# GRU over a sequence, then top-2 mixture-of-experts feed-forward with residual

A Trainium2 kernel in Tile, and a series of changes to it. Each change is traced through the code, then its result is given.

The kernel runs a 256-step GRU for 8 sequences in 16 blocks of 16 steps, keeping the state in `h` and the gates in two PSUM banks that `open_gates` seeds from projected inputs. Between steps it draws work from `queue`: input projections, routing in `choose` and `give_rows`, and feed-forward units, whose `up`, `turn` and `down` stages `feed` puts into the queue. For blocks 0 to 14, grouped in three windows of five, `send_rows` scatters token states into a DRAM buffer sorted by expert, tile units gather 128 rows with their expert's weights, scatter the results back, and `collect` adds the two weighted rows of each token to the stored sum. The last block runs every expert densely with `comb_of` weights. The body is entered under `tc.manual_schedule()`, and Tile supplies the semaphores and slots.

## The reference

~~~python
import numpy as np
import jax
import jax.numpy as jnp
def _softmax(x, axis=-1):
    return jax.nn.softmax(x, axis=axis)
def _gelu(x):
    return jax.nn.gelu(x, approximate=True)
def _silu(x):
    return jax.nn.silu(x)
def _sigmoid(x):
    return jax.nn.sigmoid(x)
def _layernorm(x, axis=-1, eps=1e-05):
    m = jnp.mean(x, axis=axis, keepdims=True)
    v = jnp.var(x, axis=axis, keepdims=True)
    return (x - m) / jnp.sqrt(v + eps)
def _scatter_add(tgt, idx, src, axis=0):
    return tgt.at[idx].add(src)
def _segment_sum(src, seg, n):
    return jax.ops.segment_sum(src, seg, n)
kernel_name = 'mk_adaln_ffn_d1_seqx_r4_c4f3bc'
def setup_inputs(seed: int=0):
    np.random.seed(seed)
    _w = jnp.asarray
    def _rec_inputs():
        import jax
        import jax.numpy as jnp
        _rk = jax.random.key(seed)
        x = -1.394e-06 + 0.9999 * jax.random.normal(jax.random.fold_in(_rk, 1), (8, 256, 512), jnp.float32)
        _lenS = 256 - jax.random.randint(jax.random.fold_in(_rk, 7), (8,), 0, max(1, 256 // 4) + 1, jnp.int32)
        _lenS2 = 256 - jax.random.randint(jax.random.fold_in(_rk, 8), (8,), 0, max(1, 256 // 4) + 1, jnp.int32)
        cond_2048 = -0.00499425 + 1.0058 * jax.random.normal(jax.random.fold_in(_rk, 11), (8, 512), jnp.float32)
        return (x, cond_2048)
    x, cond_2048 = _rec_inputs()
    def _L0_cond_setup():
        import jax, jax.numpy as jnp
        import numpy as np
        B, T, D = (16, 128, 512)
        key = jax.random.key(seed)
        k0, k1, k2, k3 = jax.random.split(key, 4)
        scale = 1.0 / np.sqrt(D)
        return {'initial_state': jax.random.normal(k0, (B, D), jnp.float32), 'inputs': jax.random.normal(k1, (B, T, D), jnp.float32), 'W_ih': jax.random.normal(k2, (D, 3 * D), jnp.float32) * scale, 'W_hh': jax.random.normal(k3, (D, 3 * D), jnp.float32) * scale, 'b_ih': jnp.zeros((3 * D,), jnp.float32), 'b_hh': jnp.zeros((3 * D,), jnp.float32)}
    _L0_cond_all = _L0_cond_setup()
    _L0_cond_in = {k: v for k, v in _L0_cond_all.items() if k in ('W_ih', 'W_hh', 'b_ih', 'b_hh')}
    del _L0_cond_all
    def _L0_ffn_setup():
        import jax, jax.numpy as jnp
        import numpy as np
        H = 512
        E = 8
        TOPK = 2
        I_MOE = 256
        I_SH = 1024
        def _silu_and_mul(gu):
            g, u = jnp.split(gu, 2, axis=-1)
            return jax.nn.silu(g) * u
        key = jax.random.key(seed)
        ks = jax.random.split(key, 6)
        s = lambda *sh: 1.0 / np.sqrt(sh[-2])
        hidden_states = jax.random.normal(ks[0], (2, 256, H), dtype=jnp.float32)
        w_gate = jax.random.normal(ks[1], (H, E), dtype=jnp.float32) * (1.0 / np.sqrt(H))
        w_gate_up = jax.random.normal(ks[2], (E, H, 2 * I_MOE), dtype=jnp.float32) * (1.0 / np.sqrt(H))
        w_down = jax.random.normal(ks[3], (E, I_MOE, H), dtype=jnp.float32) * (1.0 / np.sqrt(I_MOE))
        w_sh_gate_up = jax.random.normal(ks[4], (H, 2 * I_SH), dtype=jnp.float32) * (1.0 / np.sqrt(H))
        w_sh_down = jax.random.normal(ks[5], (I_SH, H), dtype=jnp.float32) * (1.0 / np.sqrt(I_SH))
        return {'hidden_states': hidden_states, 'w_gate': w_gate, 'w_gate_up': w_gate_up, 'w_down': w_down, 'w_sh_gate_up': w_sh_gate_up, 'w_sh_down': w_sh_down}
    _L0_ffn_all = _L0_ffn_setup()
    _L0_ffn_in = {k: v for k, v in _L0_ffn_all.items() if k in ('w_gate', 'w_gate_up', 'w_down', 'w_sh_gate_up', 'w_sh_down')}
    del _L0_ffn_all
    return {'x': x, 'cond_2048': cond_2048, 'L0_cond_W_ih': _L0_cond_in['W_ih'], 'L0_cond_W_hh': _L0_cond_in['W_hh'], 'L0_cond_b_ih': _L0_cond_in['b_ih'], 'L0_cond_b_hh': _L0_cond_in['b_hh'], 'L0_ffn_w_gate': _L0_ffn_in['w_gate'], 'L0_ffn_w_gate_up': _L0_ffn_in['w_gate_up'], 'L0_ffn_w_down': _L0_ffn_in['w_down'], 'L0_ffn_w_sh_gate_up': _L0_ffn_in['w_sh_gate_up'], 'L0_ffn_w_sh_down': _L0_ffn_in['w_sh_down']}
def reference(x, cond_2048, L0_cond_W_ih, L0_cond_W_hh, L0_cond_b_ih, L0_cond_b_hh, L0_ffn_w_gate, L0_ffn_w_gate_up, L0_ffn_w_down, L0_ffn_w_sh_gate_up, L0_ffn_w_sh_down):
    import jax
    import jax.numpy as jnp
    def _L0_cond_ref(initial_state, inputs, W_ih, W_hh, b_ih, b_hh):
        import jax, jax.numpy as jnp
        import numpy as np
        B, T, D = (16, 128, 512)
        def cell(h, x):
            gi = x @ W_ih + b_ih
            gh = h @ W_hh + b_hh
            i_r, i_z, i_n = jnp.split(gi, 3, axis=-1)
            h_r, h_z, h_n = jnp.split(gh, 3, axis=-1)
            r = jax.nn.sigmoid(i_r + h_r)
            z = jax.nn.sigmoid(i_z + h_z)
            n = jnp.tanh(i_n + r * h_n)
            h_new = (1.0 - z) * n + z * h
            return (h_new, h_new)
        xs = jnp.swapaxes(inputs, 0, 1)
        _, hs = jax.lax.scan(cell, initial_state, xs)
        return jnp.swapaxes(hs, 0, 1)
    def _L0_ffn_ref(hidden_states, w_gate, w_gate_up, w_down, w_sh_gate_up, w_sh_down):
        import jax, jax.numpy as jnp
        import numpy as np
        H = 512
        E = 8
        TOPK = 2
        I_MOE = 256
        I_SH = 1024
        def _silu_and_mul(gu):
            g, u = jnp.split(gu, 2, axis=-1)
            return jax.nn.silu(g) * u
        orig_shape = hidden_states.shape
        x = hidden_states.reshape(-1, orig_shape[-1])
        router_logits = x @ w_gate
        probs = jax.nn.softmax(router_logits, axis=-1)
        topk_w, topk_ids = jax.lax.top_k(probs, TOPK)
        topk_w = topk_w / jnp.sum(topk_w, axis=-1, keepdims=True)
        combine = jnp.sum(topk_w[..., None] * jax.nn.one_hot(topk_ids, E, dtype=x.dtype), axis=1)
        gu = jnp.einsum('th,ehf->etf', x, w_gate_up)
        act = _silu_and_mul(gu)
        eo = jnp.einsum('eti,eih->eth', act, w_down)
        routed = jnp.einsum('te,eth->th', combine, eo)
        shared = _silu_and_mul(x @ w_sh_gate_up) @ w_sh_down
        return (routed + shared).reshape(orig_shape)
    x = x + _L0_ffn_ref(_L0_cond_ref(cond_2048, x, L0_cond_W_ih, L0_cond_W_hh, L0_cond_b_ih, L0_cond_b_hh), L0_ffn_w_gate, L0_ffn_w_gate_up, L0_ffn_w_down, L0_ffn_w_sh_gate_up, L0_ffn_w_sh_down)
    return x
_drawn_inputs = setup_inputs
def setup_inputs(seed=0):
    import zlib
    import numpy as np
    out = dict(_drawn_inputs(seed))
    spreads = {'L0_cond_b_ih': (0.0, 0.1), 'L0_cond_b_hh': (0.0, 0.339)}
    factors = {}
    for name, (base, spread) in spreads.items():
        noise = np.random.default_rng([zlib.crc32(name.encode()), seed]).standard_normal(out[name].shape)
        drawn = base * np.exp(spread * noise) if base else spread * noise
        out[name] = jnp.asarray(drawn.astype(out[name].dtype))
    for name, factor in factors.items():
        out[name] = (out[name] * factor).astype(out[name].dtype)
    return out
~~~

## The kernel

This version passes the check below.

~~~python
from collections import deque
from contextlib import ExitStack
import concourse.bass as bass
import concourse.tile as tile
from concourse import mybir
from concourse.masks import make_identity, make_upper_triangular
from concourse._compat import with_exitstack
F32 = mybir.dt.float32
I32 = mybir.dt.int32
AF = mybir.ActivationFunctionType
ALU = mybir.AluOpType
AX = mybir.AxisListType
PSUM = bass.MemoryType.PSUM
P = 128
TS = 16
SC = 4
NS = 2
WINDOWS = (5, 5, 5)
@with_exitstack
def kernel_body(
    ctx: ExitStack,
    tc: tile.TileContext,
    x: bass.AP,
    h0: bass.AP,
    w_ih: bass.AP,
    w_hh: bass.AP,
    b_ih: bass.AP,
    b_hh: bass.AP,
    w_gate: bass.AP,
    w_gate_up: bass.AP,
    w_down: bass.AP,
    w_sh_gate_up: bass.AP,
    w_sh_down: bass.AP,
    out: bass.AP,
):
    nc = tc.nc
    B, T, D = x.shape
    G3 = w_ih.shape[1]
    E = w_gate.shape[1]
    IM = w_down.shape[1]
    ISH = w_sh_down.shape[0]
    NQ = D // P
    NB = T // TS
    NSH = ISH // IM
    NF = IM // P
    assert B * TS == P and D == 512 and G3 == 3 * D and IM == 256 and ISH % IM == 0
    ends = [sum(WINDOWS[: w + 1]) for w in range(len(WINDOWS))]
    assert ends[-1] < NB
    WT = max(WINDOWS) * P
    NT = (2 * WT - E) // P + E
    NM = WT // P
    n_tiles = [(2 * w * P - E) // P + E for w in WINDOWS]
    def window_of(k):
        return next((w for w, e in enumerate(ends) if k < e), None)
    const = ctx.enter_context(tc.tile_pool(name="const", bufs=1))
    wts = ctx.enter_context(tc.tile_pool(name="wts", bufs=1))
    up_pool = ctx.enter_context(tc.tile_pool(name="up", bufs=2))
    down_pool = ctx.enter_context(tc.tile_pool(name="down", bufs=3))
    xpool = ctx.enter_context(tc.tile_pool(name="xpool", bufs=5))
    one = ctx.enter_context(tc.tile_pool(name="one", bufs=1))
    state = ctx.enter_context(tc.tile_pool(name="state", bufs=1))
    two = ctx.enter_context(tc.tile_pool(name="two", bufs=2))
    three = ctx.enter_context(tc.tile_pool(name="three", bufs=3))
    kept = ctx.enter_context(tc.tile_pool(name="kept", bufs=2 * max(WINDOWS) + 2))
    dram = ctx.enter_context(tc.tile_pool(name="dram", bufs=1, space=bass.MemoryType.DRAM))
    ps_gru = ctx.enter_context(tc.tile_pool(name="ps_gru", bufs=1, space=PSUM))
    ps_mm = ctx.enter_context(tc.tile_pool(name="ps_mm", bufs=3, space=PSUM))
    ps_t = ctx.enter_context(tc.tile_pool(name="ps_t", bufs=2, space=PSUM))
    ps_o = ctx.enter_context(tc.tile_pool(name="ps_o", bufs=1, space=PSUM))
    ctx.enter_context(tc.manual_schedule())
    x_tiles = {}
    def load_x(k):
        xt = xpool.tile([P, D], F32, tag="x", name=f"x_{k}")
        for b in range(B):
            nc.sync.dma_start(xt[b * TS : (b + 1) * TS, :], x[b, k * TS : (k + 1) * TS, :])
        x_tiles[k] = xt
    load_x(0)
    wih = wts.tile([P, NQ, G3], F32, name="wih")
    for g in range(3):
        nc.sync.dma_start(
            wih[:, :, g * D : (g + 1) * D],
            w_ih[:, g * D : (g + 1) * D].rearrange("(q p) n -> p q n", p=P),
        )
    bias = const.tile([P, G3], F32, name="bias")
    nc.gpsimd.dma_start(bias, b_ih.partition_broadcast(P))
    bias_h = up_pool.tile([P, G3], F32, tag="wu", name="bias_h")
    nc.gpsimd.dma_start(bias_h, b_hh.partition_broadcast(P))
    h = state.tile([P, NQ, 32], F32, name="h")
    nc.vector.memset(h, 0.0)
    h0v = h0.rearrange("b (q j i) -> b j q i", q=NQ, j=4)
    for j in range(4):
        nc.gpsimd.dma_start(h[32 * j : 32 * j + B], h0v[:, j])
    whh = wts.tile([P, NQ, G3], F32, name="whh")
    for q in range(NQ):
        nc.sync.dma_start(whh[:, q, :], w_hh[q * P : (q + 1) * P, :])
    load_x(1)
    wg = wts.tile([P, NQ, E], F32, name="wg")
    wsu = [wts.tile([P, NQ, 2, IM], F32, name=f"wsu_{c}") for c in range(NSH)]
    wsd = [wts.tile([P, NF, D], F32, name=f"wsd_{c}") for c in range(NSH)]
    def load_shared():
        nc.sync.dma_start(wg, w_gate.rearrange("(q p) e -> p q e", p=P))
        up = w_sh_gate_up.rearrange("(q p) (two c f) -> p q two c f", p=P, two=2, f=IM)
        down = w_sh_down.rearrange("(c f p) n -> c p f n", p=P, f=NF)
        for c in range(NSH):
            for two_i in range(2):
                nc.sync.dma_start(wsu[c][:, :, two_i, :], up[:, :, two_i, c, :])
            nc.sync.dma_start(wsd[c], down[c])
    ident = const.tile([P, P], F32, name="ident")
    make_identity(nc, ident)
    tri = const.tile([P, P], F32, name="tri")
    make_upper_triangular(nc, tri, val=1.0, diag=False)
    ones = const.tile([P, P], F32, name="ones")
    nc.gpsimd.memset(ones, 1.0)
    before = const.tile([P, E, E], F32, name="before")
    upto = const.tile([P, E, E], F32, name="upto")
    nc.gpsimd.memset(before, 0.0)
    nc.gpsimd.memset(upto, 0.0)
    for e in range(E):
        if e:
            nc.gpsimd.memset(before[:, e, 0:e], 1.0)
        nc.gpsimd.memset(upto[:, e, 0 : e + 1], 1.0)
    def counting(name, step, n, channel=0):
        i = const.tile([P, n], I32, name=f"{name}_i")
        nc.gpsimd.iota(i, [[step, n]], base=0, channel_multiplier=channel)
        f = const.tile([P, n], F32, name=name)
        nc.vector.tensor_copy(f, i)
        return f
    part = counting("part", 0, 1, channel=1)
    first_row = counting("first_row", WT, E)
    tile_no = counting("tile_no", 1, NT)
    tile_row = counting("tile_row", P, NT)
    full = counting("full", P, NM)
    seeds = [const.tile([P, SC, 4 * P], F32, name=f"seeds_{i}") for i in range(NS)]
    for sd in seeds:
        nc.gpsimd.memset(sd, 0.0)
    gi = const.tile([P, 4, 4, P], F32, name="gi")
    gi_dram = [dram.tile([P, 4, 4 * P], F32, name=f"gid_{i}") for i in range(2)]
    nc.vector.tensor_tensor(
        bias[:, 0 : 2 * D], bias[:, 0 : 2 * D], bias_h[:, 0 : 2 * D], ALU.add
    )
    nc.vector.tensor_copy(
        gi[:, :, 2, :].rearrange("p j (q i) -> p j q i", i=32),
        bias_h[:, 2 * D : G3].rearrange("p (q j i) -> p j q i", j=4, i=32),
    )
    rows = [dram.tile([E * WT + P, D], F32, name=f"rows_{i}") for i in range(2)]
    none = up_pool.tile([P, NQ * D], F32, tag="wu", name="none")
    nc.gpsimd.memset(none, 0.0)
    for r in rows:
        nc.scalar.dma_start(
            r[0 : E * WT, :].rearrange("(p n r) d -> p n (r d)", p=P, r=NQ),
            none.unsqueeze(1).broadcast_to([P, E * WT // (P * NQ), NQ * D]),
        )
        nc.scalar.dma_start(r[E * WT :, :], none[:, 0:D])
    banks = [ps_gru.tile([P, 4 * P], F32, name=f"gates_{i}") for i in range(2)]
    for ps in banks:
        nc.tensor.matmul(
            ps[:, 0 : 3 * P], seeds[0][:, 0, 0:P], bias[:, 0 : 3 * P], start=True, stop=True
        )
    xT_of = {}
    def transpose_x(k):
        ps = ps_t.tile([P, NQ, P], F32, tag="tp", name=f"xTp_{k}")
        for q in range(NQ):
            nc.tensor.transpose(ps[:, q, :], x_tiles[k][:, q * P : (q + 1) * P], ident)
        xT = two.tile([P, NQ, P], F32, tag="xT", name=f"xT_{k}", bufs=1)
        nc.scalar.copy(xT, ps)
        xT_of[k] = xT
    def project(k, g):
        box = {}
        def piece(q):
            if q == 0:
                box["ps"] = ps_mm.tile([P, D], F32, tag="mm", name=f"gip_{k}_{g}")
            ps = box["ps"]
            nc.tensor.matmul(
                ps,
                xT_of[k][:, q, :],
                wih[:, q, g * D : (g + 1) * D],
                start=(q == 0),
                stop=(q == NQ - 1),
            )
            if q < NQ - 1:
                return
            nc.vector.tensor_tensor(
                gi[:, :, (0, 1, 3)[g], :].rearrange("p j (q i) -> p j q i", i=32),
                ps.rearrange("p (q j i) -> p j q i", j=4, i=32),
                bias[:, g * D : (g + 1) * D].rearrange("p (q j i) -> p j q i", j=4, i=32),
                ALU.add,
            )
            if g == 2:
                nc.sync.dma_start(
                    gi_dram[k % 2].rearrange("p j n -> p (j n)"),
                    gi.rearrange("p j a n -> p (j a n)"),
                )
                projected.add(k)
        return [(MM, lambda q=q: piece(q)) for q in range(NQ)]
    projected = set()
    def load_seeds(c):
        k, o = divmod(c * SC, TS)
        assert k in projected
        src = gi_dram[k % 2].rearrange("(b t) j n -> b j t n", t=TS)
        for j in range(4):
            nc.sync.dma_start(seeds[c % NS][32 * j : 32 * j + B], src[:, j, o : o + SC, :])
    def open_gates(n):
        c, t = divmod(n, SC)
        nc.scalar.copy(banks[n % 2][:, 0 : 3 * P], seeds[c % NS][:, t, 0 : 3 * P])
    hT_of = {}
    def transpose_state(n):
        hT = three.tile([P, NQ, 32], F32, tag="hT", name=f"hT_{n}")
        nc.vector.transpose(hT.rearrange("p q b -> p (q b)"), h.rearrange("p q i -> p (q i)"))
        hT_of[n] = hT
    whh_v = whh.rearrange("p q (a j i) -> p q a j i", j=4, i=32)
    hc_of = {}
    def step(n):
        k, t = divmod(n, TS)
        c, ts = divmod(n, SC)
        ps = banks[n % 2]
        hT = hT_of.pop(n)
        for q in range(NQ):
            for j in range(4):
                nc.tensor.matmul(
                    ps[32 * j : 32 * (j + 1), 0 : 3 * P].rearrange("p (a i) -> p a i", i=32),
                    hT[:, q, :],
                    whh_v[:, q, :, j, :],
                    start=False,
                    stop=(q == NQ - 1),
                    skip_group_check=True,
                )
        hf = h.rearrange("p q i -> p (q i)")
        rz = state.tile([P, 2 * P], F32, tag="rz", name=f"rz_{n}")
        nc.scalar.activation(rz, ps[:, 0 : 2 * P], AF.Sigmoid)
        nt = state.tile([P, P], F32, tag="nt", name=f"nt_{n}")
        nc.vector.tensor_tensor(nt, ps[:, 2 * P : 3 * P], rz[:, 0:P], ALU.mult)
        nc.vector.tensor_tensor(nt, seeds[c % NS][:, ts, 3 * P : 4 * P], nt, ALU.add)
        nn = state.tile([P, P], F32, tag="nn", name=f"nn_{n}")
        nc.scalar.activation(nn, nt, AF.Tanh)
        if n + 1 < T:
            open_gates(n + 1)
        omz = state.tile([P, P], F32, tag="omz", name=f"omz_{n}")
        nc.vector.tensor_scalar(omz, rz[:, P : 2 * P], -1.0, 1.0, ALU.mult, ALU.add)
        zh = state.tile([P, P], F32, tag="zh", name=f"zh_{n}")
        nc.vector.tensor_tensor(zh, rz[:, P : 2 * P], hf, ALU.mult)
        nc.vector.tensor_tensor(nn, omz, nn, ALU.mult)
        nc.vector.tensor_tensor(hf, nn, zh, ALU.add)
        transpose_state(n + 1)
        if t == 0:
            hc_of[k] = two.tile([P, NQ, P], F32, tag="hc", name=f"hc_{k}")
        nc.gpsimd.tensor_copy(
            hc_of[k].rearrange("p q (b t) -> p q b t", t=TS)[:, :, :, t],
            hT_of[n + 1][:, :, 0:B],
        )
    MM, TR = 0.86, 0.12
    chosen, weight_of, comb_of, slots_of, count_of, rows_of = {}, {}, {}, {}, {}, {}
    def choose(k):
        hc = hc_of[k]
        ps = ps_mm.tile([P, E], F32, tag="mm", name=f"lgp_{k}")
        for q in range(NQ):
            nc.tensor.matmul(ps, hc[:, q, :], wg[:, q, :], start=(q == 0), stop=(q == NQ - 1))
        lg = two.tile([P, E], F32, tag="lg", name=f"lg_{k}")
        nc.scalar.copy(lg, ps)
        of_j = lg.unsqueeze(1).broadcast_to([P, E, E])
        of_e = lg.unsqueeze(2).broadcast_to([P, E, E])
        gt = two.tile([P, E, E], F32, tag="gt", name=f"gt_{k}", bufs=1)
        eq = two.tile([P, E, E], F32, tag="eq", name=f"eq_{k}", bufs=1)
        nc.vector.tensor_tensor(gt, of_j, of_e, ALU.is_gt)
        nc.vector.tensor_tensor(eq, of_j, of_e, ALU.is_equal)
        nc.vector.tensor_tensor(eq, eq, before, ALU.mult)
        nc.vector.tensor_tensor(gt, gt, eq, ALU.add)
        rank = two.tile([P, E], F32, tag="rank", name=f"rank_{k}")
        nc.vector.tensor_reduce(rank, gt, AX.X, ALU.add)
        ch = two.tile([P, 2, E], F32, tag="ch", name=f"ch_{k}")
        for i in range(2):
            nc.vector.tensor_scalar(ch[:, i, :], rank, float(i), None, ALU.is_equal)
        chosen[k] = ch
        gap8 = two.tile([P, E], F32, tag="gap8", name=f"gap8_{k}")
        nc.vector.tensor_tensor(gap8, ch[:, 0, :], ch[:, 1, :], ALU.subtract)
        nc.vector.tensor_tensor(gap8, gap8, lg, ALU.mult)
        gap = two.tile([P, 1], F32, tag="gap", name=f"gap_{k}")
        nc.vector.tensor_reduce(gap, gap8, AX.X, ALU.add)
        w2 = kept.tile([P, 2], F32, tag="w2", name=f"w2_{k}")
        nc.scalar.activation(w2[:, 0:1], gap, AF.Sigmoid)
        nc.scalar.activation(w2[:, 1:2], gap, AF.Sigmoid, scale=-1.0)
        weight_of[k] = w2
    def combine_weights(k):
        ch, w2 = chosen.pop(k), weight_of.pop(k)
        comb = two.tile([P, E], F32, tag="comb", name=f"comb_{k}", bufs=1)
        nc.vector.tensor_scalar(comb, ch[:, 0, :], w2[:, 0:1], None, ALU.mult)
        nc.vector.scalar_tensor_tensor(comb, ch[:, 1, :], w2[:, 1:2], comb, ALU.mult, ALU.add)
        comb_of[k] = comb
    def give_rows(k):
        w = window_of(k)
        ch = chosen.pop(k)
        any_ = two.tile([P, E], F32, tag="any", name=f"any_{k}")
        nc.vector.tensor_tensor(any_, ch[:, 0, :], ch[:, 1, :], ALU.add)
        new = w not in count_of
        if new:
            count_of[w] = two.tile([P, E], F32, tag="count", name=f"count_{w}")
            rows_of[w] = rows[w % 2]
        ps = ps_mm.tile([P, E], F32, tag="mm", name=f"posp_{k}")
        nc.tensor.matmul(ps, tri, any_, start=True, stop=new)
        if not new:
            nc.tensor.matmul(ps, ones, count_of[w], start=False, stop=True)
        row = two.tile([P, E], F32, tag="row", name=f"row_{k}")
        nc.vector.tensor_tensor(row, ps, first_row, ALU.add)
        nc.vector.tensor_tensor(ch, ch, row.unsqueeze(1).broadcast_to([P, 2, E]), ALU.mult)
        slf = two.tile([P, 2], F32, tag="slf", name=f"slf_{k}")
        nc.vector.tensor_reduce(slf, ch, AX.X, ALU.add)
        sl = kept.tile([P, 2], I32, tag="sl", name=f"sl_{k}")
        nc.vector.tensor_copy(sl, slf)
        slots_of[k] = sl
        if new:
            nc.vector.tensor_copy(count_of[w], any_)
        else:
            nc.vector.tensor_tensor(count_of[w], count_of[w], any_, ALU.add)
    def send_rows(k):
        hc = hc_of[k]
        ps = ps_t.tile([P, D], F32, tag="tp", name=f"hrp_{k}")
        for q in range(NQ):
            nc.tensor.transpose(ps[:, q * P : (q + 1) * P], hc[:, q, :], ident)
        hr = one.tile([P, NQ, P], F32, tag="hr", name=f"hr_{k}")
        nc.scalar.copy(hr, ps.rearrange("t (p q) -> t q p", q=NQ))
        for i in range(2):
            nc.gpsimd.indirect_dma_start(
                out=rows_of[window_of(k)][:, :],
                out_offset=bass.IndirectOffsetOnAxis(ap=slots_of[k][:, i : i + 1], axis=0),
                in_=hr.rearrange("t q p -> t (q p)"),
                in_offset=None,
            )
    index_of = {}
    def lay_tiles(w):
        ps = ps_mm.tile([P, E], F32, tag="mm", name=f"cntp_{w}")
        nc.tensor.matmul(ps, ones, count_of[w], start=True, stop=True)
        more = two.tile([P, E, NM], F32, tag="more", name=f"more_{w}", bufs=1)
        cnt = two.tile([P, E], F32, tag="cnt", name=f"cnt_{w}", bufs=1)
        nc.vector.tensor_copy(cnt, ps)
        nc.vector.tensor_tensor(
            more,
            cnt.unsqueeze(2).broadcast_to([P, E, NM]),
            full.unsqueeze(1).broadcast_to([P, E, NM]),
            ALU.is_gt,
        )
        nt = two.tile([P, E], F32, tag="nte", name=f"nte_{w}", bufs=1)
        nc.vector.tensor_reduce(nt, more, AX.X, ALU.add)
        ee = two.tile([P, E, E], F32, tag="ee", name=f"ee_{w}", bufs=1)
        nc.vector.tensor_tensor(ee, upto, nt.unsqueeze(1).broadcast_to([P, E, E]), ALU.mult)
        cum = two.tile([P, E], F32, tag="cum", name=f"cum_{w}", bufs=1)
        nc.vector.tensor_reduce(cum, ee, AX.X, ALU.add)
        past = two.tile([P, NT, E], F32, tag="past", name=f"past_{w}", bufs=1)
        nc.vector.tensor_tensor(
            past,
            cum.unsqueeze(1).broadcast_to([P, NT, E]),
            tile_no.unsqueeze(2).broadcast_to([P, NT, E]),
            ALU.is_le,
        )
        ex = two.tile([P, NT], F32, tag="ex", name=f"ex_{w}", bufs=1)
        nc.vector.tensor_reduce(ex, past, AX.X, ALU.add)
        nc.vector.tensor_tensor(past, past, nt.unsqueeze(1).broadcast_to([P, NT, E]), ALU.mult)
        rw = two.tile([P, NT], F32, tag="rw", name=f"rw_{w}", bufs=1)
        nc.vector.tensor_reduce(rw, past, AX.X, ALU.add)
        nc.vector.scalar_tensor_tensor(rw, rw, -float(P), tile_row, ALU.mult, ALU.add)
        nc.vector.scalar_tensor_tensor(rw, ex, float(WT), rw, ALU.mult, ALU.add)
        nc.vector.tensor_scalar(rw, rw, float(E * WT), part, ALU.min, ALU.add)
        nc.vector.tensor_scalar(ex, ex, float(E - 1), float(P), ALU.min, ALU.mult)
        nc.vector.tensor_scalar(ex, ex, part, None, ALU.add)
        ix = two.tile([P, 2, NT], I32, tag="ix", name=f"ix_{w}")
        nc.vector.tensor_copy(ix[:, 0, :], rw)
        nc.vector.tensor_copy(ix[:, 1, :], ex)
        index_of[w] = ix
    rows_up = w_gate_up.rearrange("e (p q) n -> (e p) (q n)", q=NQ)
    rows_down = w_down.rearrange("e (p f) n -> (e p) (f n)", f=NF)
    po_of = {}
    def gated(ps, act, box, weight=None):
        nc.scalar.activation(act, ps[:, 0:IM], AF.Sigmoid)
        if weight is None:
            nc.vector.tensor_tensor(act, ps[:, 0:IM], act, ALU.mult)
        else:
            nc.vector.scalar_tensor_tensor(act, ps[:, 0:IM], weight, act, ALU.mult, ALU.mult)
        if box.get("turned"):
            final = three.tile([P, IM], F32, tag="act2", name="act2", bufs=2)
            nc.vector.tensor_tensor(
                final.rearrange("t (f p) -> t p f", f=NF),
                ps[:, IM : 2 * IM].rearrange("t (p f) -> t p f", f=NF),
                act.rearrange("t (p f) -> t p f", f=NF),
                ALU.mult,
            )
            box["act"] = final
        else:
            nc.vector.tensor_tensor(act, ps[:, IM : 2 * IM], act, ALU.mult)
            box["act"] = act
    def unit(name, box, lhs, w_up, w_down_, weight, done, before_=None):
        def up(q):
            if q == 0:
                box["ps"] = ps_mm.tile([P, 2 * IM], F32, tag="mm", name=f"gu_{name}")
            nc.tensor.matmul(box["ps"], lhs(q), w_up(q), start=(q == 0), stop=(q == NQ - 1))
            if q == NQ - 1:
                act = three.tile([P, IM], F32, tag="act", name=f"act_{name}")
                gated(box["ps"], act, box, weight and weight())
        def turn():
            ps = ps_t.tile([P, NF, P], F32, tag="tp", name=f"actTp_{name}")
            for f in range(NF):
                nc.tensor.transpose(ps[:, f, :], box["act"][:, f * P : (f + 1) * P], ident)
            actT = two.tile([P, NF, P], F32, tag="actT", name=f"actT_{name}")
            nc.scalar.copy(actT, ps)
            box["actT"] = actT
        def down(f):
            done(f, box["actT"][:, f, :], w_down_(f))
        return (
            [(NQ * TR, before_)] if before_ else [],
            [(MM, lambda q=q: up(q)) for q in range(NQ)],
            [(NF * TR, turn)],
            [(MM, lambda f=f: down(f)) for f in range(NF)],
        )
    def into_block(k, order, n):
        def done(f, lhs, rhs):
            if order == 0 and f == 0:
                po_of[k] = ps_o.tile([P, D], F32, tag="po", name=f"po_{k}")
            last = order == n - 1 and f == NF - 1
            nc.tensor.matmul(po_of[k], lhs, rhs, start=(order == 0 and f == 0), stop=last)
            if last:
                xt = x_tiles.pop(k)
                nc.vector.tensor_tensor(xt, po_of.pop(k), xt, ALU.add)
                if window_of(k) is None:
                    store(k, xt)
                else:
                    sum_dram[k] = dram.tile([P, D], F32, name=f"sum_{k}")
                    nc.sync.dma_start(sum_dram[k][:, :], xt)
        return done
    sum_dram = {}
    def store(k, xt):
        for b in range(B):
            nc.sync.dma_start(out[b, k * TS : (k + 1) * TS, :], xt[b * TS : (b + 1) * TS, :])
    def shared_unit(k, c, n):
        return unit(
            f"s{c}_{k}",
            {},
            lambda q: hc_of[k][:, q, :],
            lambda q: wsu[c][:, q].rearrange("p two f -> p (two f)"),
            lambda f: wsd[c][:, f, :],
            None,
            into_block(k, c, n),
        )
    def dense_unit(k, e, n):
        box = {}
        def fetch():
            box["wu"] = up_pool.tile([P, NQ, 2 * IM], F32, tag="wu", name=f"wue_{e}")
            box["wd"] = down_pool.tile([P, NF, D], F32, tag="wd", name=f"wde_{e}")
            nc.sync.dma_start(box["wu"], w_gate_up[e].rearrange("(q p) n -> p q n", p=P))
            nc.sync.dma_start(box["wd"], w_down[e].rearrange("(f p) n -> p f n", p=P))
        fetches.append((box, fetch))
        return unit(
            f"e{e}_{k}",
            box,
            lambda q: hc_of[k][:, q, :],
            lambda q: box["wu"][:, q, :],
            lambda f: box["wd"][:, f, :],
            lambda: comb_of[k][:, e : e + 1],
            into_block(k, NSH + e, n),
            before_=lambda: next_fetch(box),
        )
    fetches = deque()
    def next_fetch(box=None):
        if box is None:
            fetched = [b for b, _ in fetches if "wu" in b]
            if not fetches or fetched:
                return
            fetches[0][1]()
            return
        while fetches and fetches[0][0] is not box:
            raise AssertionError("order of units")
        fetches.popleft()
        if fetches:
            fetches[0][1]()
    def tile_unit(w, i):
        box = {"turned": True}
        def fetch():
            ix = index_of[w]
            box["xr"] = two.tile([P, D], F32, tag="xr", name=f"xr_{w}_{i}")
            box["wu"] = up_pool.tile([P, NQ, 2 * IM], F32, tag="wu", name=f"wut_{w}_{i}")
            box["wd"] = down_pool.tile([P, NF, D], F32, tag="wd", name=f"wdt_{w}_{i}")
            for dst, src, at in (
                (box["xr"], rows_of[w][:, :], ix[:, 0, i : i + 1]),
                (box["wu"].rearrange("p q n -> p (q n)"), rows_up, ix[:, 1, i : i + 1]),
                (box["wd"].rearrange("p f n -> p (f n)"), rows_down, ix[:, 1, i : i + 1]),
            ):
                nc.gpsimd.indirect_dma_start(
                    out=dst,
                    out_offset=None,
                    in_=src,
                    in_offset=bass.IndirectOffsetOnAxis(ap=at, axis=0),
                )
        def before_():
            ps = ps_t.tile([P, NQ, P], F32, tag="tp", name=f"xrTp_{w}_{i}")
            for q in range(NQ):
                nc.tensor.transpose(ps[:, q, :], box["xr"][:, q * P : (q + 1) * P], ident)
            xrT = one.tile([P, NQ, P], F32, tag="xrT", name=f"xrT_{w}_{i}")
            nc.scalar.copy(xrT, ps)
            box["xrT"] = xrT
            next_fetch(box)
        def done(f, lhs, rhs):
            if f == 0:
                box["y"] = ps_mm.tile([P, D], F32, tag="mm", name=f"yp_{w}_{i}")
            nc.tensor.matmul(box["y"], lhs, rhs, start=(f == 0), stop=(f == NF - 1))
            if f == NF - 1:
                y = one.tile([P, D], F32, tag="y", name=f"y_{w}_{i}")
                nc.vector.tensor_copy(y, box["y"])
                nc.gpsimd.indirect_dma_start(
                    out=rows_of[w][:, :],
                    out_offset=bass.IndirectOffsetOnAxis(
                        ap=index_of[w][:, 0, i : i + 1], axis=0
                    ),
                    in_=y,
                    in_offset=None,
                )
        fetches.append((box, fetch))
        return unit(
            f"t{i}_{w}",
            box,
            lambda q: box["xrT"][:, q, :],
            lambda q: box["wu"][:, q, :],
            lambda f: box["wd"][:, f, :],
            None,
            done,
            before_=before_,
        )
    def collect(k):
        box = {}
        def gather():
            box["x"] = two.tile([P, D], F32, tag="sum", name=f"sumx_{k}")
            nc.sync.dma_start(box["x"], sum_dram[k][:, :])
            for i in range(2):
                box[i] = one.tile([P, D], F32, tag=f"got{i}", name=f"got{i}_{k}")
                nc.gpsimd.indirect_dma_start(
                    out=box[i],
                    out_offset=None,
                    in_=rows_of[window_of(k)][:, :],
                    in_offset=bass.IndirectOffsetOnAxis(ap=slots_of[k][:, i : i + 1], axis=0),
                )
        def add():
            xt, w2 = box["x"], weight_of.pop(k)
            for i in range(2):
                nc.vector.scalar_tensor_tensor(
                    xt, box[i], w2[:, i : i + 1], xt, ALU.mult, ALU.add
                )
            store(k, xt)
        return gather, add
    queue = deque()
    pipe = []
    def feed(stages):
        for u in list(pipe):
            queue.extend(u.pop(0))
            if not u:
                pipe.remove(u)
        if stages is not None:
            before_, up, turn, down = stages
            queue.extend(before_)
            queue.extend(up)
            pipe.append([turn, down])
    def fill():
        while queue:
            queue.popleft()[1]()
    later = deque()
    def then(work):
        queue.append((0.0, work))
    transpose_x(0)
    for g in range(3):
        for _, work in project(0, g):
            work()
    transpose_state(0)
    for c in range(NS):
        load_seeds(c)
    open_gates(0)
    load_shared()
    tiles = deque()
    for k in range(NB):
        if k + 1 < NB:
            queue.append((NQ * TR, lambda k=k: transpose_x(k + 1)))
        if k > 0:
            queue.append((0.3, lambda k=k: choose(k - 1)))
            queue.append((0.2, lambda k=k: give_rows(k - 1)))
            queue.append((NQ * TR, lambda k=k: send_rows(k - 1)))
        opens = k in ends
        if opens:
            w = ends.index(k)
            queue.append((0.1, lambda w=w: lay_tiles(w)))
            last = k + (WINDOWS[w + 1] if w + 1 < len(WINDOWS) else 1)
            assert not tiles
            tiles.extend(tile_unit(w, i) for i in range(n_tiles[w]))
            dense = [dense_unit(NB - 1, e, NSH + E) for e in range(E)] if last == NB else []
        n_now = -(-len(tiles) // (last - k)) if tiles else 0
        mine = [tiles.popleft() for _ in range(n_now)]
        others = [project(k + 1, g) for g in range(3)] if k + 1 < NB else []
        if k > 0:
            others += [shared_unit(k - 1, c, NSH) for c in range(NSH)]
        order = []
        for n, u in enumerate(others):
            order.append(u)
            upto_now = (n + 1) * len(mine) // len(others)
            if not opens:
                order += mine[sum(any(o is m for m in mine) for o in order) : upto_now]
        if opens:
            order += mine
        for u in order:
            if opens and u is others[-1]:
                then(next_fetch)
            if isinstance(u, list):
                queue.extend(u)
            else:
                feed(u)
        if mine and not tiles:
            for _ in range(2):
                feed(None)
            for kk in range(ends[w] - WINDOWS[w], ends[w]):
                then(lambda kk=kk: later.extend(collect(kk)))
        total = sum(cost for cost, _ in queue)
        done = 0.0
        for t in range(TS):
            n = k * TS + t
            step(n)
            if (n + 1) % SC == 0 and (n + 1) // SC + NS - 1 < T // SC:
                load_seeds((n + 1) // SC + NS - 1)
            if t == TS // 2 and k + 2 < NB:
                load_x(k + 2)
            if later:
                later.popleft()()
            target = total * min(1.0, (t + 1) / (TS if k else TS - SC - 1))
            while queue and done < target:
                cost, work = queue.popleft()
                work()
                done += cost
        fill()
    k = NB - 1
    choose(k)
    combine_weights(k)
    next_fetch()
    for u in [*(shared_unit(k, c, NSH + E) for c in range(NSH)), *dense, None, None]:
        if later:
            later.popleft()()
        feed(u)
        fill()
    assert not later and not fetches and not pipe
_INS = [
    "x", "cond_2048", "L0_cond_W_ih", "L0_cond_W_hh", "L0_cond_b_ih", "L0_cond_b_hh",
    "L0_ffn_w_gate", "L0_ffn_w_gate_up", "L0_ffn_w_down", "L0_ffn_w_sh_gate_up", "L0_ffn_w_sh_down",
]
_OUTS = [((8, 256, 512), "float32")]
def kernel(**inputs):
    import numpy as _np
    import concourse.bacc as _bacc
    import concourse.tile as _tile
    from concourse import mybir as _mybir
    from concourse.bass_utils import run_bass_kernel_spmd as _run
    nc = _bacc.Bacc("TRN2", target_bir_lowering=False, num_devices=1)
    arrays, args = {}, []
    for name in _INS:
        a = _np.ascontiguousarray(inputs[name])
        arrays[f"in_{name}_dram"] = a
        args.append(nc.dram_tensor(f"in_{name}_dram", a.shape, _mybir.dt.from_np(a.dtype), kind="ExternalInput").ap())
    for i, (shape, dtype) in enumerate(_OUTS):
        dt = _mybir.dt.from_np(_np.dtype(dtype))
        args.append(nc.dram_tensor(f"out_{i}_dram", shape, dt, kind="ExternalOutput").ap())
    with _tile.TileContext(nc) as tc:
        kernel_body(tc, *args)
    r = _run(nc, [arrays], core_ids=[0])
    return r.results[0]["out_0_dram"]
~~~

## The check

Each version is built for the chip and then run in the instruction-level simulator with its race detector on. The run must end, and the outputs must be finite and agree with the reference within bounds. A version can fail by a data race (a PSUM bank conflict among them), a semaphore race, a deadlock, NaN or inf, wrong values, a read of memory that it has not written, or a refusal by the build. The simulator fills memory that was never written with NaN and refuses most reads of bytes that still belong to an earlier tile. Tile gives a tile its slot at its first write; tiles of one tag take their slots in the order in which the code first writes them, while other ready work may be reordered; a deadlock over slots is found when the kernel is built.

## Change 1, to the kernel above

~~~diff
--- before.py
+++ after.py
@@ -358,8 +358,7 @@
         nc.vector.scalar_tensor_tensor(rw, rw, -float(P), tile_row, ALU.mult, ALU.add)
         nc.vector.scalar_tensor_tensor(rw, ex, float(WT), rw, ALU.mult, ALU.add)
         nc.vector.tensor_scalar(rw, rw, float(E * WT), part, ALU.min, ALU.add)
-        nc.vector.tensor_scalar(ex, ex, float(E - 1), float(P), ALU.min, ALU.mult)
-        nc.vector.tensor_scalar(ex, ex, part, None, ALU.add)
+        nc.vector.tensor_scalar(ex, ex, float(E - 1), None, ALU.min)
         ix = two.tile([P, 2, NT], I32, tag="ix", name=f"ix_{w}")
         nc.vector.tensor_copy(ix[:, 0, :], rw)
         nc.vector.tensor_copy(ix[:, 1, :], ex)
@@ -469,23 +468,27 @@
         if fetches:
             fetches[0][1]()
     def tile_unit(w, i):
-        box = {"turned": True}
+        box = {}
         def fetch():
             ix = index_of[w]
             box["xr"] = two.tile([P, D], F32, tag="xr", name=f"xr_{w}_{i}")
             box["wu"] = up_pool.tile([P, NQ, 2 * IM], F32, tag="wu", name=f"wut_{w}_{i}")
             box["wd"] = down_pool.tile([P, NF, D], F32, tag="wd", name=f"wdt_{w}_{i}")
-            for dst, src, at in (
-                (box["xr"], rows_of[w][:, :], ix[:, 0, i : i + 1]),
-                (box["wu"].rearrange("p q n -> p (q n)"), rows_up, ix[:, 1, i : i + 1]),
-                (box["wd"].rearrange("p f n -> p (f n)"), rows_down, ix[:, 1, i : i + 1]),
-            ):
-                nc.gpsimd.indirect_dma_start(
-                    out=dst,
-                    out_offset=None,
-                    in_=src,
-                    in_offset=bass.IndirectOffsetOnAxis(ap=at, axis=0),
-                )
+            nc.gpsimd.indirect_dma_start(
+                out=box["xr"],
+                out_offset=None,
+                in_=rows_of[w][:, :],
+                in_offset=bass.IndirectOffsetOnAxis(ap=ix[:, 0, i : i + 1], axis=0),
+            )
+            e = nc.values_load(ix[0:1, 1, i : i + 1], engines=(mybir.EngineType.SP,), min_val=0, max_val=E - 1)
+            nc.sync.dma_start(
+                box["wu"],
+                w_gate_up[bass.ds(e, 1)].rearrange("o (q p) n -> p (o q) n", p=P),
+            )
+            nc.sync.dma_start(
+                box["wd"],
+                w_down[bass.ds(e, 1)].rearrange("o (f p) n -> p (o f) n", p=P),
+            )
         def before_():
             ps = ps_t.tile([P, NQ, P], F32, tag="tp", name=f"xrTp_{w}_{i}")
             for q in range(NQ):
~~~

The change has `tile_unit` load `box["wu"]` and `box["wd"]` by sync DMAs at an expert number read from `ix`, in `(q p)` and `(f p)` row order, and drops `"turned"`. Two things are to be checked: whether `e` loaded from `ix[0:1, 1, i : i + 1]` names the tile's expert within `E - 1`, and whether `xrT`, filled from `hr` rows, matches the channel order of `wu`.

`lay_tiles` derives `ex` from a matmul of `ones` with `count_of[w]`, so all 128 partitions hold the same number. `rw` uses `ex` before the new `ALU.min` with `float(E - 1)`, and `part` is no longer added to `ex`. Entry `ix[0:1, 1, i : i + 1]` is the tile's expert, 0 to 7, with the padding value 8 clamped to 7. The first place holds.

In `send_rows`, `ps` column 128q + p is channel 128q + p, and `nc.scalar.copy(hr, ps.rearrange("t (p q) -> t q p", q=NQ))` puts channel 4p + q at `hr[t, q, p]`. Scatter, gather and transposes keep this, so `xrT[p, q, :]` is channel 4p + q. The new DMA puts row 128q + p in `wu[p, q, :]`. The Trainium skill's page "TensorE: Matmul & The Clock Gate" gives a matmul as `lhsT.T @ rhs`, so equal partitions are paired.

The two indices agree only where 3p = 127q, at channels 0 and 511. The other 510 channels meet foreign weight rows. The `down` side agrees at 128f + p, but `collect` adds wrong expert outputs to blocks 0 to 14 of `out`.

Verdict: it gives wrong values.

Result: the version gave wrong values.

~~~text
output 0 (8, 256, 512): relative error 9.712e-02 (under 2e-2 is asked for); farthest at (4, 0, 61): 1.193577527999878 for -0.002909421920776367
~~~

## Change 2, to the kernel above

~~~diff
--- before.py
+++ after.py
@@ -56,13 +56,14 @@
     wts = ctx.enter_context(tc.tile_pool(name="wts", bufs=1))
     up_pool = ctx.enter_context(tc.tile_pool(name="up", bufs=2))
     down_pool = ctx.enter_context(tc.tile_pool(name="down", bufs=3))
-    xpool = ctx.enter_context(tc.tile_pool(name="xpool", bufs=5))
+    xpool = ctx.enter_context(tc.tile_pool(name="xpool", bufs=4))
     one = ctx.enter_context(tc.tile_pool(name="one", bufs=1))
     state = ctx.enter_context(tc.tile_pool(name="state", bufs=1))
     two = ctx.enter_context(tc.tile_pool(name="two", bufs=2))
     three = ctx.enter_context(tc.tile_pool(name="three", bufs=3))
     kept = ctx.enter_context(tc.tile_pool(name="kept", bufs=2 * max(WINDOWS) + 2))
     dram = ctx.enter_context(tc.tile_pool(name="dram", bufs=1, space=bass.MemoryType.DRAM))
+    dram2 = ctx.enter_context(tc.tile_pool(name="dram2", bufs=2, space=bass.MemoryType.DRAM))
     ps_gru = ctx.enter_context(tc.tile_pool(name="ps_gru", bufs=1, space=PSUM))
     ps_mm = ctx.enter_context(tc.tile_pool(name="ps_mm", bufs=3, space=PSUM))
     ps_t = ctx.enter_context(tc.tile_pool(name="ps_t", bufs=2, space=PSUM))
@@ -366,7 +367,7 @@
         index_of[w] = ix
     rows_up = w_gate_up.rearrange("e (p q) n -> (e p) (q n)", q=NQ)
     rows_down = w_down.rearrange("e (p f) n -> (e p) (f n)", f=NF)
-    po_of = {}
+    po_of, results_of = {}, {}
     def gated(ps, act, box, weight=None):
         nc.scalar.activation(act, ps[:, 0:IM], AF.Sigmoid)
         if weight is None:
@@ -472,7 +473,7 @@
         box = {"turned": True}
         def fetch():
             ix = index_of[w]
-            box["xr"] = two.tile([P, D], F32, tag="xr", name=f"xr_{w}_{i}")
+            box["xr"] = three.tile([P, D], F32, tag="xr", name=f"xr_{w}_{i}")
             box["wu"] = up_pool.tile([P, NQ, 2 * IM], F32, tag="wu", name=f"wut_{w}_{i}")
             box["wd"] = down_pool.tile([P, NF, D], F32, tag="wd", name=f"wdt_{w}_{i}")
             for dst, src, at in (
@@ -501,8 +502,12 @@
             if f == NF - 1:
                 y = one.tile([P, D], F32, tag="y", name=f"y_{w}_{i}")
                 nc.vector.tensor_copy(y, box["y"])
+                if w not in results_of:
+                    results_of[w] = dram2.tile(
+                        [E * WT + P, D], F32, tag="results", name=f"results_{w}"
+                    )
                 nc.gpsimd.indirect_dma_start(
-                    out=rows_of[w][:, :],
+                    out=results_of[w][:, :],
                     out_offset=bass.IndirectOffsetOnAxis(
                         ap=index_of[w][:, 0, i : i + 1], axis=0
                     ),
@@ -530,7 +535,7 @@
                 nc.gpsimd.indirect_dma_start(
                     out=box[i],
                     out_offset=None,
-                    in_=rows_of[window_of(k)][:, :],
+                    in_=results_of[window_of(k)][:, :],
                     in_offset=bass.IndirectOffsetOnAxis(ap=slots_of[k][:, i : i + 1], axis=0),
                 )
         def add():
~~~

The change cuts `xpool` to four buffers, moves `xr` to the three-buffer pool, and sends tile outputs to a per-window `results` DRAM tile that `collect` reads. Two things are to be checked: whether the slot that `load_x(k + 2)` takes can be released without waiting on work queued behind that load, and whether every row `collect` gathers from `results_of` has been written by a `tile_unit`.

Block 0's `x` tile is last read by `nc.sync.dma_start(sum_dram[k][:, :], xt)`, after the last `down` of `shared_unit(0, 3, 4)`. That unit is fed last in block 1, so its `turn` joins at block 2's first feed and its `down` at the second. Block 2's queue costs 33.38: 1.46 of small work, 10.32 of projections, four feeds of 5.40. After step 7 the target is 16.69, and work stops at 17.18, the end of the first feed.

At `t == TS // 2` the call `load_x(4)` therefore comes before that `down`. Blocks 0 to 3 hold all four slots, and block 0's is the earliest to go. Its release needs the sum store, which stands behind `load_x(4)` on `nc.sync` under `tc.manual_schedule()`. The load waits for the slot, and the store waits behind the load: a closed circle.

For `results_of`, an expert gets as many 128-row tiles as its count needs, and all experts together at most (1280 - 8) // 128 + 8 = 17, which is `n_tiles`. Every slot that `collect` names is scattered first, so this place holds.

Verdict: it deadlocks.

Result: the version deadlocked.

~~~text
DeadlockException: Deadlock detected!
Tile x_4_1939 (needed by I-1940, InstDMACopy from kernel.py::76) is waiting for a slot of tag 'x' of pool 'xpool' (bufs=4); all of that tag's slots are held by x_0_103, x_1_131, x_2_598, x_3_1244.
If the tiles on a line above must be live at the same time, raise bufs= for their tag or give some of them another tag.
  line 664, in kernel: with _tile.TileContext(nc) as tc:
~~~

## Change 3, to the kernel above

~~~diff
--- before.py
+++ after.py
@@ -63,6 +63,7 @@
     three = ctx.enter_context(tc.tile_pool(name="three", bufs=3))
     kept = ctx.enter_context(tc.tile_pool(name="kept", bufs=2 * max(WINDOWS) + 2))
     dram = ctx.enter_context(tc.tile_pool(name="dram", bufs=1, space=bass.MemoryType.DRAM))
+    dram2 = ctx.enter_context(tc.tile_pool(name="dram2", bufs=2, space=bass.MemoryType.DRAM))
     ps_gru = ctx.enter_context(tc.tile_pool(name="ps_gru", bufs=1, space=PSUM))
     ps_mm = ctx.enter_context(tc.tile_pool(name="ps_mm", bufs=3, space=PSUM))
     ps_t = ctx.enter_context(tc.tile_pool(name="ps_t", bufs=2, space=PSUM))
@@ -142,15 +143,6 @@
         gi[:, :, 2, :].rearrange("p j (q i) -> p j q i", i=32),
         bias_h[:, 2 * D : G3].rearrange("p (q j i) -> p j q i", j=4, i=32),
     )
-    rows = [dram.tile([E * WT + P, D], F32, name=f"rows_{i}") for i in range(2)]
-    none = up_pool.tile([P, NQ * D], F32, tag="wu", name="none")
-    nc.gpsimd.memset(none, 0.0)
-    for r in rows:
-        nc.scalar.dma_start(
-            r[0 : E * WT, :].rearrange("(p n r) d -> p n (r d)", p=P, r=NQ),
-            none.unsqueeze(1).broadcast_to([P, E * WT // (P * NQ), NQ * D]),
-        )
-        nc.scalar.dma_start(r[E * WT :, :], none[:, 0:D])
     banks = [ps_gru.tile([P, 4 * P], F32, name=f"gates_{i}") for i in range(2)]
     for ps in banks:
         nc.tensor.matmul(
@@ -293,7 +285,7 @@
         new = w not in count_of
         if new:
             count_of[w] = two.tile([P, E], F32, tag="count", name=f"count_{w}")
-            rows_of[w] = rows[w % 2]
+            rows_of[w] = dram2.tile([E * WT + P, D], F32, tag="rows", name=f"rows_{w}")
         ps = ps_mm.tile([P, E], F32, tag="mm", name=f"posp_{k}")
         nc.tensor.matmul(ps, tri, any_, start=True, stop=new)
         if not new:
@@ -366,7 +358,7 @@
         index_of[w] = ix
     rows_up = w_gate_up.rearrange("e (p q) n -> (e p) (q n)", q=NQ)
     rows_down = w_down.rearrange("e (p f) n -> (e p) (f n)", f=NF)
-    po_of = {}
+    po_of, results_of = {}, {}
     def gated(ps, act, box, weight=None):
         nc.scalar.activation(act, ps[:, 0:IM], AF.Sigmoid)
         if weight is None:
@@ -501,8 +493,12 @@
             if f == NF - 1:
                 y = one.tile([P, D], F32, tag="y", name=f"y_{w}_{i}")
                 nc.vector.tensor_copy(y, box["y"])
+                if w not in results_of:
+                    results_of[w] = dram2.tile(
+                        [E * WT + P, D], F32, tag="results", name=f"results_{w}"
+                    )
                 nc.gpsimd.indirect_dma_start(
-                    out=rows_of[w][:, :],
+                    out=results_of[w][:, :],
                     out_offset=bass.IndirectOffsetOnAxis(
                         ap=index_of[w][:, 0, i : i + 1], axis=0
                     ),
@@ -530,7 +526,7 @@
                 nc.gpsimd.indirect_dma_start(
                     out=box[i],
                     out_offset=None,
-                    in_=rows_of[window_of(k)][:, :],
+                    in_=results_of[window_of(k)][:, :],
                     in_offset=bass.IndirectOffsetOnAxis(ap=slots_of[k][:, i : i + 1], axis=0),
                 )
         def add():
~~~

The change removes the two zero-filled `rows` buffers, allocates `rows` per window from `dram2`, and puts tile outputs in a separate `results` tile that `collect` reads. Two things are to be checked: whether every row `collect` gathers from `results_of[w]` has been written by a `tile_unit`, and whether every row the `xr` gather reads from `rows_of[w]` has been written before it.

`give_rows` places a token at row 640e plus its position among the expert's tokens. `lay_tiles` gives each expert one tile per 128 tokens begun, at most (1280 - 8) // 128 + 8 = 17 in all, equal to `n_tiles`. Each tile scatters 128 rows of `y` to `results_of[w]`, and `collect` joins `later` only after the two `feed(None)` calls. Its rows are all written, so the first place holds.

`rows_of[w]` now has one writer, `send_rows`: 5 blocks of 128 tokens, twice, or 1280 of 5248 rows. The zero fill is gone, and `y` goes elsewhere. The 17 `xr` gathers name 17 × 128 = 2176 rows, with the padding rows counted each time.

An expert whose count is not a multiple of 128 ends in a tile whose rows run past that count. Were all counts multiples, ten tiles would be used and seven padding tiles would read rows 5120 to 5247, which no token's slot names. Either way window 0's `xr` gathers read unwritten rows of `rows_of[0]`, filled with NaN, before any `collect` begins.

Verdict: it produces NaN or inf.

Result: the version produced NaN or inf.

~~~text
NonfiniteError: rows_0_913 has 44544 nan elements, 67.96875% of the runs that the gather moves
~~~

## Change 4, to the kernel above

~~~diff
--- before.py
+++ after.py
@@ -316,7 +316,7 @@
         for q in range(NQ):
             nc.tensor.transpose(ps[:, q * P : (q + 1) * P], hc[:, q, :], ident)
         hr = one.tile([P, NQ, P], F32, tag="hr", name=f"hr_{k}")
-        nc.scalar.copy(hr, ps.rearrange("t (p q) -> t q p", q=NQ))
+        nc.scalar.copy(hr.rearrange("t q p -> t (q p)"), ps)
         for i in range(2):
             nc.gpsimd.indirect_dma_start(
                 out=rows_of[window_of(k)][:, :],
~~~

The change makes `send_rows` copy `ps` into `hr` in straight column order instead of regrouping it from `(p q)` to `q p`. Two things are to be checked: whether the flattened view of `hr` takes all `D` columns of `ps`, and whether the channels in `xrT[:, q, :]` are those of the `w_gate_up` rows that `rows_up` places in `wu[:, q, :]`.

`hr` is a `[P, NQ, P]` tile, so `hr.rearrange("t q p -> t (q p)")` has 4 × 128 = 512 columns. `ps` is `[P, D]` with `D` = 512, and the four transposes fill all of it. The copy takes every column once, and the first place holds.

`hc[p, q, :]` is channel 128q + p, so `ps` column 128q + p is that channel, and `hr` now keeps this order. The scatter into `rows_of`, the gather into `xr` and the transposes in `before_` preserve it: `xrT[p, q, :]` is channel 128q + p. `rows_up` is `"e (p q) n -> (e p) (q n)"`, gathered at row 128e + p, so `wu[p, q, :]` is weight row 4p + q. By the Trainium skill's page "TensorE: Matmul & The Clock Gate" the product is `lhsT.T @ rhs`, which sums over equal partitions.

Only 3p = 127q makes both indices equal, at channels 0 and 511. The remaining 510 are multiplied by other channels' weights. The `"turned"` path still matches `wd` at 2p + f, but its inputs are already wrong, and `collect` carries them into `out` for blocks 0 to 14.

Verdict: it gives wrong values.

Result: the version gave wrong values.

~~~text
output 0 (8, 256, 512): relative error 9.710e-02 (under 2e-2 is asked for); farthest at (4, 0, 279): 1.4195362329483032 for 0.3663139045238495
~~~

## Change 5, to the kernel above

~~~diff
--- before.py
+++ after.py
@@ -316,7 +316,7 @@
         for q in range(NQ):
             nc.tensor.transpose(ps[:, q * P : (q + 1) * P], hc[:, q, :], ident)
         hr = one.tile([P, NQ, P], F32, tag="hr", name=f"hr_{k}")
-        nc.scalar.copy(hr, ps.rearrange("t (p q) -> t q p", q=NQ))
+        nc.scalar.copy(hr.rearrange("t q p -> t (q p)"), ps)
         for i in range(2):
             nc.gpsimd.indirect_dma_start(
                 out=rows_of[window_of(k)][:, :],
@@ -358,8 +358,7 @@
         nc.vector.scalar_tensor_tensor(rw, rw, -float(P), tile_row, ALU.mult, ALU.add)
         nc.vector.scalar_tensor_tensor(rw, ex, float(WT), rw, ALU.mult, ALU.add)
         nc.vector.tensor_scalar(rw, rw, float(E * WT), part, ALU.min, ALU.add)
-        nc.vector.tensor_scalar(ex, ex, float(E - 1), float(P), ALU.min, ALU.mult)
-        nc.vector.tensor_scalar(ex, ex, part, None, ALU.add)
+        nc.vector.tensor_scalar(ex, ex, float(E - 1), None, ALU.min)
         ix = two.tile([P, 2, NT], I32, tag="ix", name=f"ix_{w}")
         nc.vector.tensor_copy(ix[:, 0, :], rw)
         nc.vector.tensor_copy(ix[:, 1, :], ex)
@@ -469,23 +468,27 @@
         if fetches:
             fetches[0][1]()
     def tile_unit(w, i):
-        box = {"turned": True}
+        box = {}
         def fetch():
             ix = index_of[w]
             box["xr"] = two.tile([P, D], F32, tag="xr", name=f"xr_{w}_{i}")
             box["wu"] = up_pool.tile([P, NQ, 2 * IM], F32, tag="wu", name=f"wut_{w}_{i}")
             box["wd"] = down_pool.tile([P, NF, D], F32, tag="wd", name=f"wdt_{w}_{i}")
-            for dst, src, at in (
-                (box["xr"], rows_of[w][:, :], ix[:, 0, i : i + 1]),
-                (box["wu"].rearrange("p q n -> p (q n)"), rows_up, ix[:, 1, i : i + 1]),
-                (box["wd"].rearrange("p f n -> p (f n)"), rows_down, ix[:, 1, i : i + 1]),
-            ):
-                nc.gpsimd.indirect_dma_start(
-                    out=dst,
-                    out_offset=None,
-                    in_=src,
-                    in_offset=bass.IndirectOffsetOnAxis(ap=at, axis=0),
-                )
+            nc.gpsimd.indirect_dma_start(
+                out=box["xr"],
+                out_offset=None,
+                in_=rows_of[w][:, :],
+                in_offset=bass.IndirectOffsetOnAxis(ap=ix[:, 0, i : i + 1], axis=0),
+            )
+            e = nc.values_load(ix[0:1, 1, i : i + 1], engines=(mybir.EngineType.SP,), min_val=0, max_val=E - 1)
+            nc.sync.dma_start(
+                box["wu"],
+                w_gate_up[bass.ds(e, 1)].rearrange("o (q p) n -> p (o q) n", p=P),
+            )
+            nc.sync.dma_start(
+                box["wd"],
+                w_down[bass.ds(e, 1)].rearrange("o (f p) n -> p (o f) n", p=P),
+            )
         def before_():
             ps = ps_t.tile([P, NQ, P], F32, tag="tp", name=f"xrTp_{w}_{i}")
             for q in range(NQ):
~~~

The change stores `hr` in straight column order, loads `wu` and `wd` by sync DMAs at an expert number read from `ix`, and drops `"turned"`. Two things are to be checked: whether the channel orders of `xrT` and `actT` match the rows now held in `wu` and `wd`, and whether `e` from `ix[0:1, 1, i : i + 1]` is the tile's expert within `E - 1`.

`hc[p, q, :]` is channel 128q + p, and the straight copy leaves that channel at `hr` column 128q + p. Scatter, gather and transposes keep the column order, so `xrT[p, q, :]` is channel 128q + p. The DMA with `"o (q p) n -> p (o q) n"` puts row 128q + p in `wu[p, q, :]`. Without `"turned"`, `gated` leaves `act` in column order, `actT[p, f, :]` is inner index 128f + p, and `"o (f p) n -> p (o f) n"` gives `wd[p, f, :]` that same row. Both products pair equal indices.

`ex` counts, per tile, the experts whose cumulative tile total is at most `tile_no`. It comes from a matmul with `ones`, so every partition holds the same integer, 0 to 8. `rw` consumes the unclamped value first; `ALU.min` with `float(E - 1)` then maps padding to 7. Partition 0 of `ix` is thus the tile's expert, inside `min_val=0, max_val=E - 1`.

Each fetch made in a unit's `before_` stands behind the releases that it needs: `wu` waits on the `up` of the fetching unit before that one, and `wd` on the `down` of the fetching unit two before it, both queued before `before_`. The first fetch of windows 1 and 2 follows the `feed(None)` calls that drained the window before it, and window 0's first fetch needs only a `wu` slot that the setup code has finished with.

Verdict: it passes the check.

Result: the version passed the check.
